# A change to a kernel

A Trainium2 kernel in Tile. Each change is traced through the code before it is run; then its result is given, and at the end why.

## The inputs

The reference program's inputs, by name, type and shape:

~~~text
L0_attn_u: float32 [4, 2048, 512]
L0_attn_W_omega: float32 [64, 512]
L0_attn_b_omega: float32 [64]
L0_attn_W_zeta: float32 [64, 512]
L0_attn_b_zeta: float32 [64]
L0_attn_W_B: float32 [128, 512]
L0_attn_b_B: float32 [128]
L0_attn_C: float32 [512, 128]
L0_attn_D_mat: float32 [512, 512]
L0_ffn_W_r: float32 [512, 512]
L0_ffn_W_k: float32 [512, 512]
L0_ffn_W_v: float32 [512, 512]
L0_ffn_mu_r: float32 [512]
L0_ffn_mu_k: float32 [512]
L0_c: float32 [4, 512]
L0_wmod: float32 [512, 3072]
~~~

## The kernel

This version passes the check below. Parts that the changes do not touch are left out, as marked.

~~~python
from contextlib import ExitStack
import concourse.bass as bass
import concourse.tile as tile
from concourse import mybir
from concourse.bass import ts
from concourse.masks import make_identity
from concourse._compat import with_exitstack
F32 = mybir.dt.float32
AF = mybir.ActivationFunctionType
ALU = mybir.AluOpType
PSUM = bass.MemoryType.PSUM
DRAM = bass.MemoryType.DRAM
# ... lines 13 to 17 left out
P = 128
B, T, D, M = 4, 2048, 512, 64
KC = D // P
W = 256
NT = W // P
Q = B // 2
L = 8
NB = T // W
NCH = W // L
QC = Q * NCH
SA, CM, CA, SB, CB = range(5)
class Unit:
    def __init__(self, i):
        self.s, self.b = divmod(i, B)
        self.t0 = self.s * W
        self.tag = f"{self.s}_{self.b}"
@with_exitstack
def adaln_layer_kernel(ctx: ExitStack, tc: tile.TileContext, x, x_t, c_t, wmod, w_gate, w_b, b_gate, b_f, c_mat, d_mat,
                       d_t, w_r, w_k, w_v, mu_r, mu_k, out):
    nc = tc.nc
    const = ctx.enter_context(tc.tile_pool(name="const", bufs=1))
    dram = ctx.enter_context(tc.tile_pool(name="dram", bufs=1, space=DRAM))
# ... lines 40 to 45 left out
    mod_by_piece = const.tile([P, KC, 5, B], F32, name="mod")
    mod = mod_by_piece.rearrange("p k i b -> p i k b")
    gb = const.tile([P, KC, B], F32, name="gb")
    d0 = const.tile([P, B, D], F32, name="d0")
    cg = const.tile([P, B, D], F32, name="cg")
    dg = const.tile([P, B, KC, D], F32, name="dg")
    wgb = const.tile([P, B, KC, 4 * M], F32, name="wgb")
    wvb = const.tile([P, B, KC, D], F32, name="wvb")
    bias = const.tile([P, 2, B], F32, name="bias")
# ... lines 55 to 59 left out
    wr = const.tile([P, KC, D], F32, name="wr")
    wk = const.tile([P, KC, D], F32, name="wk")
# ... lines 62 to 65 left out
    ga = const.tile([P, KC, B], F32, name="ga")
# ... lines 67 to 69 left out
    carow = const.tile([B, D], F32, name="carow")
    pmean = const.tile([P, KC, 2 * B], F32, name="pmean")
    ct = const.tile([P, KC, B], F32, name="ct")
    sig = const.tile([P, KC, B], F32, name="sig")
    st = const.tile([P, KC, B], F32, name="st")
    p1 = ctx.enter_context(tc.tile_pool(name="p1", bufs=1))
    p2 = ctx.enter_context(tc.tile_pool(name="p2", bufs=2))
    p3 = ctx.enter_context(tc.tile_pool(name="p3", bufs=3))
    ps1 = ctx.enter_context(tc.tile_pool(name="ps1", bufs=1, space=PSUM))
    ps2 = ctx.enter_context(tc.tile_pool(name="ps2", bufs=2, space=PSUM))
    ps3 = ctx.enter_context(tc.tile_pool(name="ps3", bufs=3, space=PSUM))
    def room_transposed(u):
        return p3.tile([P, KC, W], F32, tag="xt", name=f"xt_{u.tag}")
    def load_transposed(u, t, queue=nc.sync):
        for n in range(NT):
            queue.dma_start(t[:, :, ts(n, P)], x_t[u.b, u.t0 // P + n])
    def load_natural(u, t, queue=nc.sync):
        queue.dma_start(t, x[u.b, u.t0 : u.t0 + W, :].rearrange("(n p) d -> p n d", p=P))
    def pick(dst, row, b, stop=True):
        nc.tensor.matmul(dst, ident[:B, b : b + 1].broadcast_to([B, P]), row, start=True, stop=stop)
    def tile_stats(src, mv, name):
        stats = p2.tile([P, 6], F32, tag="stats", name=f"stats_{name}")
# ... lines 92 to 116 stand in the diff
            self.r = rs[:, unit.b, unit.t0 // P : unit.t0 // P + NT]
        def load(self):
            self.xs = []
            for n in range(NT):
                t = p3.tile([P, D], F32, tag="xs", name=f"xs_{self.u.tag}_{n}")
                nc.sync.dma_start(t, x[self.u.b, self.u.t0 + n * P : self.u.t0 + (n + 1) * P, :])
                self.xs.append(t)
        def norm_dve(self):
            tag = self.u.tag
            mv = p2.tile([P, NT, 2], F32, tag="mv", name=f"mv_a{tag}")
            for n in range(NT):
                tile_stats(self.xs[n], mv[:, n, :], f"a{tag}_{n}")
            var = p2.tile([P, NT], F32, tag="var", name=f"var_{tag}")
            nc.vector.tensor_scalar_add(var, mv[:, :, 1], EPS)
            nc.gpsimd.tensor_tensor(self.r, var, neg_half, ALU.pow)
        def norm(self, junk=False):
            tag = self.u.tag
            mean = p2.tile([P, NT], F32, tag="nmean", name=f"nmean_{tag}")
            var = p2.tile([P, NT], F32, tag="var", name=f"var_{tag}")
            to = self.xs
            if junk:
                t = p1.tile([P, 2, W], F32, tag="g", name=f"junk_{tag}")
                to = [t.rearrange("p i w -> p (i w)")] * NT
            for n, (t, src) in enumerate(zip(to, self.xs)):
                nc.scalar.activation(t, src, AF.Identity, scale=-1.0 / D, accum_out=mean[:, n : n + 1])
            for n, (t, src) in enumerate(zip(to, self.xs)):
                nc.scalar.activation(
                    t, src if junk else t, AF.Square, scale=1.0 if junk else -float(D), bias=mean[:, n : n + 1],
                    accum_out=var[:, n : n + 1],
                )
            nc.gpsimd.tensor_scalar(var, var, 1.0 / D, EPS, ALU.mult, ALU.add)
            nc.gpsimd.tensor_tensor(self.r, var, neg_half, ALU.pow)
        def send(self, queue=nc.sync):
            self.row = dram.tile([W], F32, tag=f"st{self.u.tag}", name=f"st_{self.u.tag}")
            queue.dma_start(self.row.rearrange("(n p) -> p n", p=P), self.r)
        def load_t(self):
            self.xt = room_transposed(self.u)
            load_transposed(self.u, self.xt)
        def spread(self, queue=nc.sync):
            self.bc = p2.tile([P, W], F32, tag="bc", name=f"bc_{self.u.tag}")
            queue.dma_start(self.bc, self.row.unsqueeze(0).broadcast_to([P, W]))
        def diagonal(self, room):
            self.diag = room
            for n in range(NT):
                nc.vector.tensor_scalar_mul(self.diag[:, ts(n, P)], ident, self.r[:, n : n + 1])
        def spread_now(self):
            self.bc = p2.tile([P, W], F32, tag="bc", name=f"bc_{self.u.tag}")
            pb = ps3.tile([P, W], F32, tag="px", name=f"pb_{self.u.tag}")
            for n in range(NT):
                nc.tensor.matmul(pb[:, ts(n, P)], ones, self.diag[:, ts(n, P)], start=True, stop=True)
            nc.scalar.copy(self.bc, pb)
        def project(self, pg=None):
            u = self.u
            b = u.b
            self.pg = pg or ps1.tile([P, 2, W], F32, tag="pg", name=f"pg_{u.tag}")
            for i in range(2):
                for k in range(KC):
# ... lines 174 to 206 stand in the diff
            nc.scalar.activation(t, t, AF.Ln, bias=1.0)
        def soften(lo, hi):
            t = env["t"][:, lo:hi]
            o, z = (pre[:, j].rearrange("p l q c -> p (l q c)")[:, lo:hi] for j in range(2))
            nc.vector.scalar_tensor_tensor(o, o, 0.0, t, ALU.max, ALU.add)
            nc.vector.tensor_scalar(o, o, OMEGA_MIN, OMEGA_MAX, ALU.max, ALU.min)
            nc.vector.scalar_tensor_tensor(o, o, DT, o, ALU.mult, ALU.mult)
            nc.vector.tensor_scalar(t, o, DT, 1.0, ALU.mult, ALU.add)
            nc.vector.scalar_tensor_tensor(z, z, 1.0, t, ALU.add, ALU.mult)
            nc.vector.reciprocal(z, z)
        def at(kind, l):
            return pre[:, kind, l].rearrange("p q c -> p (q c)")
        def both(l):
            return f[:, :, l].rearrange("p i q c -> p i (q c)")
        cols = []
        def chunk_step(l):
# ... lines 223 to 229 stand in the diff
                nc.vector.tensor_scalar_mul(new[:, 1, 0], al, DT)
                nc.vector.scalar_tensor_tensor(new[:, 0, 1], al, -1.0, gl, ALU.mult, ALU.mult)
                cols.append(new)
                return
            prev = cols[-1]
            uv = place(p1, "uv", f"uv{l}", 6 * qc, 6 * QC).rearrange("p (i j n) -> p i j n", i=2, j=3)
            gv = place(p1, "gv", f"gv{l}", 3 * qc, 3 * QC).rearrange("p (j n) -> p j n", j=3)
            nc.vector.tensor_mul(
                uv.rearrange("p i j n -> p (i j) n"),
                prev.rearrange("p i j n -> p (i j) n"),
                al.unsqueeze(1).broadcast_to([P, 6, qc]),
            )
            nc.vector.tensor_mul(gv, uv[:, 1], gl.unsqueeze(1).broadcast_to([P, 3, qc]))
# ... lines 243 to 247 left out
        def join(v):
# ... lines 249 to 251 left out
            n = qc >> (v + 1)
            early, late = low[:, :, :, :, 0], low[:, :, :, :, 1]
            up, tmp = (
                place(p1, tag, f"{tag}_{v}", 6 * n, width).rearrange("p (i j n) -> p i j n", i=2, j=3)
                for tag, width in ((f"up{v}", 6 * (QC >> (v + 1))), ("uptmp", 3 * QC))
            )
            for i, dst in enumerate((up, tmp)):
                nc.vector.tensor_mul(
                    dst,
# ... lines 261 to 269 left out
            levels.append(up)
        def apply(dst, m, state, n):
            pr = place(p1, "pr", f"pr{len(levels)}", 4 * n, 2 * QC).rearrange("p (i j n) -> p i j n", i=2, j=2)
            nc.vector.tensor_mul(pr, m[:, :, 0:2], state.unsqueeze(1).broadcast_to([P, 2, 2, n]))
            nc.vector.tensor_add(pr[:, :, 0, :], pr[:, :, 0, :], pr[:, :, 1, :])
            nc.vector.tensor_add(dst, pr[:, :, 0, :], m[:, :, 2])
# ... lines 276 to 282 stand in the diff
            m = levels.pop().rearrange("p i j (n two) -> p i j n two", two=2)[:, :, :, :, 0]
            n = qc >> (len(levels) + 1)
            step = qc // n
            by = env["sts"].rearrange("p i (n r) -> p i n r", r=step)
            apply(by[:, :, :, step // 2], m, by[:, :, :, 0], n)
        def state_step(l):
            prev = env["sts"] if l == 0 else both(l - 1)
            now = both(l)
            uv, uf = (
                place(p1, tag, f"{tag}_{l}", 2 * qc, 2 * QC).rearrange("p (i n) -> p i n", i=2) for tag in ("uv2", "uf2")
            )
            gv = place(p1, "gv2", f"gv2_{l}", qc, QC)
            nc.vector.tensor_mul(uv, prev, at(1, l).unsqueeze(1).broadcast_to([P, 2, qc]))
            nc.vector.tensor_mul(gv, uv[:, 1], at(0, l))
            nc.vector.tensor_add(uf, uv, now)
# ... lines 298 to 321 stand in the diff
        def __init__(self, unit):
            self.u, self.tag = unit, f"c{unit.tag}"
        def room(self):
            self.x = p3.tile([P, NT, D], F32, tag="x", name=f"x_{self.u.tag}")
        def load(self):
            u = self.u
            if not hasattr(self, "x"):
                self.room()
                load_natural(u, self.x)
            if not hasattr(self, "h"):
                self.h = room_transposed(u)
                load_transposed(u, self.h)
        def shift(self):
            xt = self.x
            nc.gpsimd.tensor_tensor(xt, xt, d0[:, self.u.b, :].unsqueeze(1).broadcast_to([P, NT, D]), ALU.add)
        def direct(self, n):
            u = self.u
            pd = ps3.tile([P, D], F32, tag="px", name=f"pd_{self.tag}_{n}")
            for k in range(KC):
                nc.tensor.matmul(pd, self.h[:, k, ts(n, P)], dg[:, u.b, k, :], start=(k == 0), stop=(k == KC - 1))
            return pd
        def add_direct(self, n, pd):
            u, xt = self.u, self.x[:, n, :]
            r = rs[:, u.b, u.t0 // P + n : u.t0 // P + n + 1]
            nc.vector.scalar_tensor_tensor(xt, pd, r, xt, ALU.mult, ALU.add)
        def products(self):
            self.pd = [self.direct(n) for n in range(NT)]
        def add_products(self):
            for n in range(NT):
                self.add_direct(n, self.pd[n])
        pd = None
        row = None
        def rows(self, n):
            pc = ps3.tile([P, D], F32, tag="px", name=f"pc_{self.tag}_{n}")
            if self.row is not None:
                pick(pc, self.row, self.u.b, stop=False)
            return pc
        def states(self, n, pc):
            u = self.u
            nc.tensor.matmul(pc, y_of[u.s][:, u.b, ts(n, P)], cg[:, u.b, :], start=(self.row is None), stop=True)
        def attend(self, between):
            xt = self.x
            mv = p2.tile([P, NT, 2], F32, tag="mv", name=f"mv_{self.tag}")
            pcs = None
            if self.pd is not None:
                pcs = [self.rows(n) for n in range(NT)]
            for n in range(NT):
                pd = self.direct(n) if self.pd is None else None
                pc = pcs[n] if pcs else self.rows(n)
# ... lines 371 to 388 left out
        def mix(self, between):
            xn, b = self.xn, self.u.b
            mixed = self.mixed = p1.tile([P, 2, KC, W], F32, tag="mixed", name=f"mixed_{self.tag}")
# ... lines 392 to 399 left out
            for g in range(KC // 2):
                pt = ps2.tile([P, 2, W], F32, tag="pt", name=f"pt_{self.tag}_{g}")
# ... lines 402 to 405 left out
            for i in (1, 0):
                for k in (0, 2, 1, 3):
                    pt, m = pts[k // 2][:, k % 2, :], mixed[:, i, k, :]
# ... lines 409 to 419 left out
        def key(self):
            mixed = self.mixed
            act = self.act = p1.tile([P, KC, W], F32, tag="act", name=f"act_{self.tag}")
            for e in range(KC // 2):
                pk = ps2.tile([P, 2, W], F32, tag="pm", name=f"pk_{self.tag}_{e}")
# ... lines 425 to 433 left out
        def receptance(self):
            mixed = self.mixed
            self.r = []
            for n in range(NT):
                pr = ps2.tile([P, D], F32, tag="pm", name=f"pr_{self.tag}_{n}")
                for k in range(KC):
                    nc.tensor.matmul(pr, mixed[:, 0, k, ts(n, P)], wr[:, k, :], start=(k == 0), stop=(k == KC - 1))
                r = p2.tile([P, D], F32, tag="r", name=f"r_{self.tag}_{n}")
                nc.scalar.activation(r, pr, AF.Sigmoid)
                self.r.append(r)
        def value(self, between):
            act, xt, u = self.act, self.x, self.u
            for n in range(NT):
                pv = ps2.tile([P, D], F32, tag="pm", name=f"pv_{self.tag}_{n}")
                for k in range(KC):
                    nc.tensor.matmul(pv, act[:, k, ts(n, P)], wvb[:, u.b, k, :], start=(k == 0), stop=(k == KC - 1))
                r = self.r[n]
                nc.vector.tensor_mul(r, pv, r)
                nc.vector.tensor_add(r, r, xt[:, n, :])
                nc.sync.dma_start(out[u.b, u.t0 + n * P : u.t0 + (n + 1) * P, :], r)
                if n == 0:
                    between()
    fin = [Finish(Unit(i)) for i in range(NB * B)]
    gts = [Gates(Unit(i)) for i in range(NB * B)]
    def wmod_to(dst, j, pieces=1):
# ... lines 459 to 464 left out
        return dst
    def weights_to(dst, src, queue):
        queue.dma_start(dst, src.rearrange("(k p) n -> p k n", p=P))
    side = []
    def take(budget):
        if side and side[0] is None:
            side.pop(0)
        while side and side[0] is not None and budget > 0:
            f, cost = side.pop(0)
            f()
            budget -= cost
    for f in fin[:3]:
        f.room()
    for i in (0, 2, 1):
        gts[i].xt = room_transposed(gts[i].u)
    fin[0].h, fin[1].h = gts[0].xt, gts[1].xt
    for i in range(3):
        gts[i].xs = [fin[i].x[:, n, :] for n in range(NT)]
    def load_both(i):
        load_natural(gts[i].u, fin[i].x)
        load_transposed(gts[i].u, gts[i].xt)
    wraw = p1.tile([P, KC, 2, 2 * M], F32, tag="xn", name="wraw")
    mixed_room = p1.tile([P, 2, KC, W], F32, tag="mixed", name="dt_room")
    dt = mixed_room.rearrange("p i k w -> p (i k w)").rearrange("p (k n) -> p k n", k=KC)
    dn, wn = wr, wvb[:, 3]
    room = p2.tile([P, B, W], F32, tag="y", name="room").rearrange("p b w -> p (b w)")
    cn = room[:, :D].rearrange("p (k n) -> p k n", k=KC)
    d0row = room[:B, D:]
    nc.sync.dma_start(ct, c_t.rearrange("(k p) b -> p k b", p=P))
    wm_ca = wmod_to(wvb[:, 0], 1, pieces=4)
    for i, src in enumerate((w_gate, w_b)):
        weights_to(wraw[:, :, i, :], src, nc.scalar)
    nc.vector.memset(ones, 1.0)
    nc.vector.memset(neg_half, -0.5)
    nc.vector.memset(start, 0.0)
    nc.scalar.activation(sig, ct, AF.Sigmoid)
    nc.vector.tensor_mul(st, ct, sig)
    nc.scalar.dma_start(bcol[:, 0], b_gate.rearrange("j m -> (j m)"))
    nc.scalar.dma_start(bcol[:, 1], b_f.rearrange("j m -> (j m)"))
# ... lines 504 to 522 stand in the diff
    def turned(row, name):
        n = row.shape[0]
        pt = ps2.tile([P, KC, n], F32, tag="pt", name=f"cols_{name}")
        for k in range(KC):
            nc.tensor.transpose(pt[:, k, :], row[:, ts(k, P)], ident[:n, :n])
        return pt
    def gate_cols(dst, pt, name):
        raw, sgn = (const.tile([P, KC, B], F32, name=f"{kind}{name}") for kind in ("raw", "sgn"))
        nc.scalar.copy(raw, pt)
        nc.gpsimd.tensor_scalar(sgn, raw, 0.0, 2.0, ALU.is_ge, ALU.mult)
        nc.gpsimd.tensor_scalar(sgn, sgn, 1.0, 0.0, ALU.subtract, ALU.add)
        nc.gpsimd.tensor_tensor(dst, raw, sgn, ALU.mult)
        nc.gpsimd.tensor_scalar(dst, dst, GATE_MIN, 0.0, ALU.max, ALU.add)
        nc.gpsimd.tensor_tensor(dst, dst, sgn, ALU.mult)
    def shared_products(b):
        pw = ps2.tile([P, 4 * M], F32, tag="pm", name=f"pw{b}")
        for k in range(KC):
            nc.tensor.matmul(
                pw, mod[:, CM, k, b : b + 1].broadcast_to([P, P]), wraw[:, k].rearrange("p i n -> p (i n)"),
                start=(k == 0), stop=(k == KC - 1),
            )
        return pw
    def shared_weights(b, pw):
        for k in range(KC):
            nc.vector.scalar_tensor_tensor(
# ... lines 548 to 555 stand in the diff
        nc.vector.tensor_mul(dg[:, b], dn, pc.unsqueeze(1).broadcast_to([P, KC, D]))
# ... lines 557 to 562 stand in the diff
                if self.shift is None:
                    nc.scalar.mul(a, self.src[:, e, :], self.scale[:, e, b : b + 1])
                else:
                    nc.scalar.activation(
                        a, self.src[:, e, :], AF.Identity, scale=self.scale[:, e, b : b + 1],
                        bias=self.shift[:, e, b : b + 1],
# ... lines 569 to 582 stand in the diff
            self.b = b
            self.nat = cg[:, b, :].rearrange("p (k n) -> p k n", k=KC)
        def rows(self):
            for e in range(KC):
                nc.scalar.mul(self.nat[:, e, :], cn[:, e, :], ga[:, e, self.b : self.b + 1])
        def turn(self):
            self.pt = ps3.tile([P, D], F32, tag="px", name=f"turn_c{self.b}")
            for e in range(KC):
                nc.tensor.transpose(self.pt[:, ts(e, P)], self.nat[:, e, :], ident)
        def keep(self):
            nc.scalar.copy(cg[:, self.b, :], self.pt)
    def shift_factors():
        nc.gpsimd.tensor_scalar(omus, mus, -1.0, 1.0, ALU.mult, ALU.add)
        nc.gpsimd.tensor_scalar(musm, mus, 1.0, 0.0, ALU.subtract, ALU.add)
        for b in range(B):
            scale = mod[:, CB, :, b].unsqueeze(1).broadcast_to([P, 2, KC])
            shift = mod[:, SB, :, b].unsqueeze(1).broadcast_to([P, 2, KC])
            nc.gpsimd.tensor_tensor(now_f[:, b], mus, scale, ALU.mult)
            nc.gpsimd.tensor_tensor(prev_f[:, b], omus, scale, ALU.mult)
# ... lines 602 to 608 stand in the diff
    nc.scalar.activation(spare, neg_half[:, :1], AF.Exp)
# ... lines 610 to 742 stand in the diff
        gts[j].deliver()
    def turn(*jobs):
        for t in jobs:
            t.turn()
            t.keep()
    def rows(*jobs):
        for t in jobs:
            t.rows()
    def norm_send(j):
        gts[j].norm()
        gts[j].send()
# ... lines 754 to 846 stand in the diff
            if i + 2 < len(fin):
                fin[i + 2].load()
            if i + 10 < len(gts):
                gts[i + 10].load()
            f.key()
            if i + 9 < len(gts):
                norm_send(i + 9)
            if at == B - 2:
                left = sum(e[1] for e in side if e)
                a, a2, b_, c = 0.45 * left, 0.11 * left, 0.33 * left, 0.11 * left
            else:
                a, a2, b_, c = 5.5, 1.2, 4.0, 1.2
            take(a)
            if ahead:
                ahead.attend(lambda: take(a2))
            take(b_)
            f.receptance()
            if ahead:
                ahead.mix(fin[i + 2].shift if i + 2 < len(fin) else lambda: None)
            if i + 9 < len(gts):
                gts[i + 9].load_t()
                gts[i + 9].spread()
            if i + 8 < len(gts):
                gates(i + 8)
            f.value(lambda: take(c))
        if at == B - 1 and i + 8 < len(gts):
            assert not side
            side += scan(i // B + 2)
            take(0.1)
_OUT = ((B, T, D), "float32")
# ... lines 877 to 913 left out
~~~

## The check

Each version is built for the chip and then run in the instruction-level simulator with its race detector on. The run must end, and the outputs must be finite and agree with the reference within bounds. A version can fail by a data race, a semaphore race, a deadlock, NaN or inf, wrong values, a read of memory that it has not written, or a refusal by the build. The simulator fills memory that was never written with NaN and refuses most reads of bytes that still belong to an earlier tile. Tile gives a tile its slot at its first write; tiles of one tag take their slots in the order in which the code first writes them, while other ready work may be reordered; a deadlock over slots is found when the kernel is built. The race detector takes semaphore waits and drains, with what follows from them, as order. Queue order serves between TensorE's matmuls and transposes, except in the row-tile case below; on another engine it does not order a compute instruction's write after an earlier compute instruction's read, whatever the distance. It also counts as data races, when nothing orders them, two engines on one PSUM bank and 32-partition quadrant, reads included; two matmuls from different row tiles of one tiling mode into one bank and quadrant; and two Pool instructions in which different Q7 cores both read or both write the same 16 partitions, the cores being counted from each operand's start partition. A wait on an engine's compute instruction covers its earlier compute instructions. Most reads of SBUF or PSUM bytes last written under another tensor's name are refused, padding included.

## Change 1, to the kernel above

~~~diff
--- before.py
+++ after.py
@@ -92,25 +92,19 @@
         nc.vector.bn_stats(stats, src)
         nc.vector.bn_aggr(mv, stats)
     y_of = {}
-    class Part:
-        def __init__(self, s, q0, nq, pre, f):
-            self.s, self.q0, self.nq, self.qc = s, q0, nq, nq * NCH
+    class Block:
+        def __init__(self, s):
             self.pre, self.f = (
-                t.rearrange("p (j l q c) -> p j l q c", j=2, l=L, q=nq) for t in (pre, f)
+                p2.tile([P, 2 * L * QC], F32, tag=tag, name=f"{tag}_{s}").rearrange(
+                    "p (j l q c) -> p j l q c", j=2, l=L, q=Q
+                )
+                for tag in ("pre", "f")
             )
-            self.tag = f"{s}_{q0}"
-    parts_of = {}
-    def part(s, q):
-        if s not in parts_of:
-            pre, f = (
-                p2.tile([P, 2 * L * QC], F32, tag=tag, name=f"{tag}_{s}") for tag in ("pre", "f")
-            )
-            if s == 0:
-                n = 2 * L * NCH
-                parts_of[s] = [Part(s, h, 1, pre[:, ts(h, n)], f[:, ts(h, n)]) for h in range(Q)]
-            else:
-                parts_of[s] = [Part(s, 0, Q, pre, f)] * Q
-        return parts_of[s][q]
+    blocks = {}
+    def block(s):
+        if s not in blocks:
+            blocks[s] = Block(s)
+        return blocks[s]
     class Gates:
         def __init__(self, unit):
             self.u = unit
@@ -174,33 +168,31 @@
                     nc.tensor.matmul(
                         self.pg[:, i, :], wgb[:, b, k, ts(i, P)], self.xt[:, k, :], start=(k == 0), stop=(k == KC - 1)
                     )
-        def multiply(self):
-            self.g = p1.tile([P, 2, W], F32, tag="g", name=f"g_{self.u.tag}")
+        def multiply(self, tag="g"):
+            self.g = p1.tile([P, 2, W], F32, tag=tag, name=f"g_{self.u.tag}")
             nc.vector.tensor_mul(self.g, self.pg, self.bc.unsqueeze(1).broadcast_to([P, 2, W]))
         def deliver(self, share=False):
             u, g = self.u, self.g
             s, b = u.s, u.b
             q, hs = b // 2, slice((b % 2) * M, (b % 2) * M + M)
-            to = part(s, q)
+            to = block(s)
             for i, dst in enumerate((to.pre, to.f)):
                 for j in range(2):
                     src = slice(j * M, j * M + M)
-                    there = dst[hs, j, :, q - to.q0, :].rearrange("p l c -> p c l")
+                    there = dst[hs, j, :, q, :].rearrange("p l c -> p c l")
                     here = g[src, i, :].rearrange("p (c l) -> p c l", l=L)
                     if share and i == 1:
                         nc.vector.tensor_scalar_add(there, here, bias[src, i, b : b + 1])
                     else:
                         nc.scalar.activation(there, here, AF.Identity, bias=bias[src, i, b : b + 1])
-    def scan(s, q=0):
-        to = part(s, q)
-        pre, f, nq, qc = to.pre, to.f, to.nq, to.qc
-        n_soft = nq * W
+    def scan(s):
+        pre, f, nq, qc = block(s).pre, block(s).f, Q, QC
         env = {}
         def place(pool, tag, name, n, width):
-            return pool.tile([P, width], F32, tag=tag, name=f"{name}_{to.tag}")[:, :n]
+            return pool.tile([P, width], F32, tag=tag, name=f"{name}_{s}")[:, :n]
         def soften_act():
             o, z = (pre[:, j].rearrange("p l q c -> p (l q c)") for j in range(2))
-            t = env["t"] = place(p1, "soft", "soft", n_soft, Q * W)
+            t = env["t"] = place(p1, "soft", "soft", Q * W, Q * W)
             nc.scalar.activation(t, o, AF.Abs)
             nc.scalar.activation(t, t, AF.Exp, scale=-1.0)
             nc.scalar.activation(z, z, AF.Exp)
@@ -223,7 +215,7 @@
             new = place(p2, "new", f"new{l}", 6 * qc, 6 * QC).rearrange("p (i j n) -> p i j n", i=2, j=3)
             gl, al = at(0, l), at(1, l)
             if l == 0:
-                copy = nc.vector.tensor_copy if s == 0 else nc.scalar.copy
+                copy = nc.vector.tensor_copy if s < 2 else nc.scalar.copy
                 copy(new[:, 0, 0], al)
                 copy(new[:, 1, 1], al)
                 copy(new[:, :, 2], both(0))
@@ -276,7 +268,7 @@
         def fall_start():
             sts = env["sts"] = place(p1, "sts", "sts", 2 * qc, 2 * QC).rearrange("p (i n) -> p i n", i=2)
             sc = sts.rearrange("p i (q c) -> p i q c", q=nq)
-            state = start[:, :, to.q0 : to.q0 + nq]
+            state = start
             nc.vector.tensor_copy(sc[:, :, :, 0], state)
             apply(state, levels.pop(), sc[:, :, :, 0], nq)
         def fall():
@@ -298,24 +290,22 @@
             nc.vector.tensor_sub(now[:, 0], uf[:, 0], gv)
             nc.vector.scalar_tensor_tensor(now[:, 1], uv[:, 0], DT, uf[:, 1], ALU.mult, ALU.add)
         def by_batch():
-            if s not in y_of:
-                y_of[s] = p2.tile([P, B, W], F32, tag="y", name=f"y_{s}")
-            for q in range(nq):
+            y_of[s] = p2.tile([P, B, W], F32, tag="y", name=f"y_{s}")
+            for q in range(Q):
                 t = [pre[:, i].rearrange("p l q c -> p (l q c)")[:, ts(q, W)] for i in range(2)]
                 for i in range(2):
                     nc.scalar.copy(t[i].rearrange("p (c l) -> p l c", l=L), f[:, i, :, q, :])
                 for r in range(2):
                     for i in range(2):
-                        nc.sync.dma_start(y_of[s][ts(i, M), 2 * (to.q0 + q) + r, :], t[i][ts(r, M), :])
+                        nc.sync.dma_start(y_of[s][ts(i, M), 2 * q + r, :], t[i][ts(r, M), :])
         depth = NCH.bit_length() - 1
-        part_cost = 1.0 if nq == Q else 0.58
         steps = (
             [(lambda h=h: soften(h * W, (h + 1) * W), 3.5) for h in range(nq)]
-            + [(lambda l=l: chunk_step(l), (1.8 if l else 0.7) * part_cost) for l in range(L)]
-            + [(lambda v=v: join(v), 1.0 * part_cost) for v in range(depth)]
-            + [(fall_start, 0.8 * part_cost)]
-            + [(fall, 0.6 * part_cost) for v in range(depth)]
-            + [(lambda l=l: state_step(l), 1.25 * part_cost) for l in range(L)]
+            + [(lambda l=l: chunk_step(l), (1.8 if l else 0.7)) for l in range(L)]
+            + [(lambda v=v: join(v), 1.0) for v in range(depth)]
+            + [(fall_start, 0.8)]
+            + [(fall, 0.6) for v in range(depth)]
+            + [(lambda l=l: state_step(l), 1.25) for l in range(L)]
         )
         return [(soften_act, 0), None] + steps + [None, (by_batch, 0)]
     class Finish:
@@ -504,19 +494,24 @@
     for i, mu in enumerate((mu_r, mu_k)):
         nc.scalar.dma_start(mus[:, i, :], mu.rearrange("(k p) -> p k", p=P))
     load_natural(gts[0].u, fin[0].x)
+    load_transposed(gts[0].u, gts[0].xt)
     wm_sa = wmod_to(wvb[:, 1], 0)
-    load_transposed(gts[0].u, gts[0].xt)
     load_both(1)
+    load_natural(gts[2].u, fin[2].x)
+    gts[3].load()
+    load_transposed(gts[2].u, gts[2].xt)
+    gts[3].xt = p1.tile([P, KC, W], F32, tag="act", name="xt_3")
+    load_transposed(gts[3].u, gts[3].xt)
     weights_to(dn, d_mat, nc.sync)
     weights_to(dt, d_t, nc.sync)
     wm_ga = wmod_to(wvb[:, 2], 2)
-    def rows_of(left, right, n, name):
-        pr = ps2.tile([P, D], F32, tag="pm", name=f"rows_{name}")
+    def rows_of(left, right, n, name, room=(ps2, "pm")):
+        pr = room[0].tile([P, D], F32, tag=room[1], name=f"rows_{name}")
         for k in range(KC):
             nc.tensor.matmul(pr[:n, :], left(k), right[:, k, :], start=(k == 0), stop=(k == KC - 1))
         return pr[:n, :]
-    def mod_rows(wm, name, to=None, plus=0.0):
-        pr = rows_of(lambda k: st[:, k, :], wm, B, name)
+    def mod_rows(wm, name, to=None, plus=0.0, room=(ps2, "pm")):
+        pr = rows_of(lambda k: st[:, k, :], wm, B, name, room)
         row = p2.tile([P, D], F32, tag="r", name=f"row_{name}")[:B, :] if to is None else to
         nc.scalar.activation(row, pr, AF.Identity, bias=plus)
         return row
@@ -548,8 +543,8 @@
                 wgb[:, b, k, :], wraw[:, k].rearrange("p i n -> p (i n)"), mod[:, CA, k, b : b + 1], pw,
                 ALU.mult, ALU.subtract,
             )
-    def scale_rows(b):
-        pc = ps3.tile([P, D], F32, tag="px", name=f"pca{b}")
+    def scale_rows(b, room=(ps3, "px")):
+        pc = room[0].tile([P, D], F32, tag=room[1], name=f"pca{b}")
         pick(pc, carow, b)
         return pc
     def d_scaled(b, pc):
@@ -557,6 +552,7 @@
     class Turn:
         def __init__(self, dst, src, scale, b, shift=None, name=""):
             self.dst, self.src, self.scale, self.b, self.shift, self.name = dst, src, scale, b, shift, name
+            self.room = (ps2, "pm") if name == "d" and b < 2 else (ps3, "px")
         def rows(self):
             for e in range(KC):
                 a, b = self.dst[:, e, :], self.b
@@ -569,14 +565,14 @@
                     )
         def turn(self):
             self.pts = [
-                ps2.tile([P, D], F32, tag="pt" if k < 2 else "pm", name=f"turn_{self.name}{self.b}_{k}")
-                for k in range(KC)
+                pool.tile([P, D], F32, tag=tag, name=f"turn_{self.name}{self.b}_{k}")
+                for k, (pool, tag) in enumerate([(ps2, "pt")] * 2 + [self.room] * 2)
             ]
             for k, pt in enumerate(self.pts):
                 for e in range(KC):
                     nc.tensor.transpose(pt[:, ts(e, P)], self.dst[:, e, ts(k, P)], ident)
         def keep(self):
-            for k in (2, 3, 0, 1):
+            for k in (2, 3, 0, 1) if self.name == "d" and self.b < 2 else range(KC):
                 nc.scalar.copy(self.dst[:, k, :], self.pts[k])
     class TurnC:
         def __init__(self, b):
@@ -602,7 +598,7 @@
             nc.gpsimd.tensor_tensor(first_f[:, b], musm, shift, ALU.mult)
     def shift_rows():
         for b in range(B):
-            pr = ps3.tile([P, D], F32, tag="px", name=f"pd0_{b}")
+            pr = ps2.tile([P, D], F32, tag="pt", name=f"pd0_{b}")
             pick(pr, d0row, b)
             nc.scalar.copy(d0[:, b, :], pr)
     mod_rows(wm_ca, "ca", carow, 1.0)
@@ -610,133 +606,140 @@
     pt = turned(carow, "ca")
     nc.vector.tensor_copy(mod[:, CA], pt)
     nc.vector.tensor_scalar_mul(mod[:, CM], mod[:, CA], 1.0 / D)
+    px, pm = (ps3, "px"), (ps2, "pm")
     gts[0].norm_dve()
     pws = [shared_products(b) for b in range(2)]
     shared_weights(0, pws[0])
     gts[0].diagonal(cg[:, 0, :W])
+    gts[1].norm_dve()
+    gts[0].spread_now()
+    gts[0].project()
+    shared_weights(1, pws[1])
+    gts[1].diagonal(cg[:, 1, :W])
+    pws = [shared_products(2)]
+    gts[0].multiply()
+    gts[1].spread_now()
+    gts[1].project(ps3.tile([P, 2, W], F32, tag="px", name="pg_1"))
+    gts[2].norm_dve()
+    shared_weights(2, pws[0])
+    pws = [shared_products(3)]
+    gts[2].diagonal(cg[:, 2, :W])
+    gts[1].multiply("soft")
     row = mod_rows(wm_sa, "sa")
-    shared_weights(1, pws[1])
-    gts[0].spread_now()
-    load_natural(gts[2].u, fin[2].x)
-    load_transposed(gts[2].u, gts[2].xt)
     wm_gb = wmod_to(wvb[:, 0], 5)
     weights_to(cn, c_mat, nc.sync)
     wm_cb = wmod_to(wvb[:, 1], 4)
-    gts[3].load()
-    gts[3].xt = p1.tile([P, KC, W], F32, tag="act", name="xt_3")
-    load_transposed(gts[3].u, gts[3].xt)
-    gts[0].project()
-    gts[1].norm_dve()
-    gts[1].diagonal(cg[:, 1, :W])
+    shared_weights(3, pws[0])
+    gts[3].norm_dve()
+    gts[2].spread_now()
+    gts[2].project()
     nc.vector.tensor_copy(mod[:, SA], turned(row, "sa"))
     pb = ps2.tile([P, 2, B], F32, tag="pt", name="pbias")
     for i in range(2):
         for k in range(KC):
             nc.tensor.matmul(pb[:, i, :], wraw[:, k, i, :], mod[:, SA, k, :], start=(k == 0), stop=(k == KC - 1))
-    gts[0].multiply()
+    gts[3].diagonal(cg[:, 3, :W])
     nc.vector.tensor_add(bias, pb, bcol.unsqueeze(2).broadcast_to([P, 2, B]))
-    gts[1].spread_now()
     gts[0].deliver(share=True)
-    gts[1].project(ps3.tile([P, 2, W], F32, tag="px", name="pg_1"))
-    pcs = [scale_rows(b) for b in range(2)]
-    pw = shared_products(2)
-    shared_weights(2, pw)
-    d_scaled(0, pcs[0])
-    gts[1].multiply()
+    gts[3].spread_now()
     gts[1].deliver(share=True)
-    side += scan(0, 0)
+    gts[2].multiply()
+    gts[2].deliver(share=True)
+    gts[3].project(ps3.tile([P, 2, W], F32, tag="px", name="pg_3"))
+    gts[3].multiply("soft")
+    gts[3].deliver(share=True)
+    pcas = [scale_rows(b) for b in range(2)]
+    side += scan(0)
     take(0.1)
+    for b in range(2):
+        d_scaled(b, pcas[b])
+    gts[4].load()
     weights_to(wk, w_k, nc.sync)
-    weights_to(wn, w_v, nc.sync)
-    d_scaled(1, pcs[1])
-    gts[2].norm_dve()
-    gts[2].send(nc.gpsimd)
     take(100)
     pr = rows_of(lambda k: mod_by_piece[:, k, SA : CM + 1, :].rearrange("p i b -> p (i b)"), dt, 2 * B, "mean")
-    row = p2.tile([P, D], F32, tag="r", name="row_mean")[: 2 * B, :]
-    nc.scalar.copy(row, pr)
+    rowm = p2.tile([P, D], F32, tag="r", name="row_mean")[: 2 * B, :]
+    nc.scalar.copy(rowm, pr)
     rowa = mod_rows(wm_ga, "ga")
     wm_sb = wmod_to(wvb[:, 2], 3)
-    ptm = turned(row, "mean")
-    nc.scalar.copy(pmean, ptm)
-    pta = turned(rowa, "ga")
-    gate_cols(ga, pta, "a")
+    nc.scalar.copy(pmean, turned(rowm, "mean"))
+    gate_cols(ga, turned(rowa, "ga"), "a")
     nc.gpsimd.tensor_tensor(d0c, pmean[:, :, :B], ga, ALU.mult)
     nc.gpsimd.tensor_tensor(off, pmean[:, :, B:], ga, ALU.mult)
     nc.gpsimd.tensor_scalar(off, off, -1.0, 0.0, ALU.mult, ALU.add)
     turn_d = [Turn(dg[:, b], dg[:, b], ga, b, off, "d") for b in range(B)]
     turn_c = [TurnC(b) for b in range(B)]
     turn_v = [Turn(wvb[:, b], wn, gb, b, None, "v") for b in range(B)]
-    row = mod_rows(wm_gb, "gb")
-    gts[3].norm()
-    gts[3].send(nc.gpsimd)
+    xs67 = p1.tile([P, 4, D], F32, tag="mixed", name="xs67")
+    gts[4].norm()
+    gts[4].send(nc.gpsimd)
+    rowb = mod_rows(wm_gb, "gb", room=px)
     turn_d[0].rows()
-    gate_cols(gb, turned(row, "gb"), "b")
-    row = mod_rows(wm_cb, "cb")
-    turn_c[0].rows()
-    nc.scalar.activation(mod[:, CB], turned(row, "cb"), AF.Identity, bias=1.0)
-    turn_d[0].turn()
-    turn_d[0].keep()
-    turn_c[0].turn()
-    turn_c[0].keep()
+    rowc = mod_rows(wm_cb, "cb", room=px)
+    gts[5].load()
     xt45 = wvb[:, 1].rearrange("p k d -> p (k d)").rearrange("p (i k w) -> p i k w", i=2, k=KC)
-    gts[4].load()
     for i in (4, 5):
         gts[i].xt = xt45[:, i - 4]
         load_transposed(gts[i].u, gts[i].xt)
-    row = mod_rows(wm_sb, "sb")
-    turn_d[1].rows()
-    turn_c[1].rows()
-    nc.scalar.copy(mod[:, SB], turned(row, "sb"))
-    shift_factors()
-    gts[2].spread(nc.gpsimd)
-    gts[3].spread(nc.gpsimd)
+    for i in (6, 7):
+        gts[i].xs = [xs67[:, NT * (i - 6) + n, :] for n in range(NT)]
+        load_natural(gts[i].u, xs67[:, NT * (i - 6) : NT * (i - 5), :])
+    gate_cols(gb, turned(rowb, "gb"), "b")
+    nc.scalar.activation(mod[:, CB], turned(rowc, "cb"), AF.Identity, bias=1.0)
     pr = ps2.tile([P, D], F32, tag="pt", name="pd0row")
     for e in range(KC):
         nc.tensor.transpose(pr[:B, ts(e, P)], d0c[:, e, :], ident)
     nc.scalar.copy(d0row, pr[:B, :])
-    for f in fin[:B]:
-        f.row = d0row
+    turn_d[0].turn()
+    turn_d[0].keep()
+    row = mod_rows(wm_sb, "sb", room=px)
+    xt67 = wvb[:, 2].rearrange("p k d -> p (k d)").rearrange("p (i k w) -> p i k w", i=2, k=KC)
+    for i in (6, 7):
+        gts[i].xt = xt67[:, i - 6]
+        load_transposed(gts[i].u, gts[i].xt)
+    turn_c[0].rows()
+    turn_c[0].turn()
+    turn_c[0].keep()
+    gts[4].spread(nc.gpsimd)
+    turn_d[1].rows()
+    nc.scalar.copy(mod[:, SB], turned(row, "sb"))
+    shift_factors()
+    gts[5].norm()
+    gts[5].send(nc.gpsimd)
     fin[0].products()
     turn_d[1].turn()
     turn_d[1].keep()
+    turn_c[1].rows()
+    gts[4].project()
+    pcas = [scale_rows(b, pm) for b in range(2, B)]
     turn_c[1].turn()
     turn_c[1].keep()
+    shift_rows()
+    gts[5].spread(nc.gpsimd)
+    take(1)
+    fin[0].add_products()
+    for n in range(NT):
+        nc.vector.tensor_add(fin[0].x[:, n, :], fin[0].x[:, n, :], d0[:, 0, :])
+    d_scaled(2, pcas[0])
+    gts[6].norm()
+    gts[6].send(nc.gpsimd)
+    fin[0].attend(lambda: None)
+    d_scaled(3, pcas[1])
+    weights_to(wr, w_r, nc.sync)
+    weights_to(wn, w_v, nc.sync)
+    gts[5].project(ps3.tile([P, 2, W], F32, tag="px", name="pg_5"))
+    gts[4].multiply()
+    gts[7].norm()
+    gts[7].send(nc.gpsimd)
+    gts[6].spread(nc.gpsimd)
+    fin[0].mix(fin[1].shift)
+    gts[8].load_t()
+    gts[4].deliver(share=True)
+    gts[5].multiply()
+    gts[5].deliver(share=True)
+    gts[7].spread(nc.gpsimd)
     turn_v[0].rows()
-    gts[4].norm()
-    gts[4].send(nc.gpsimd)
-    turn_v[0].turn()
-    turn_v[0].keep()
-    pw = shared_products(3)
-    gts[2].project()
-    take(1)
-    gts[5].load()
-    gts[5].norm()
-    gts[5].send(nc.gpsimd)
-    fin[0].add_products()
-    shared_weights(3, pw)
-    gts[2].multiply()
-    d_scaled(2, scale_rows(2))
-    fin[0].attend(lambda: None)
-    gts[2].deliver()
-    gts[4].spread(nc.gpsimd)
-    gts[3].project()
-    gts[3].multiply()
-    gts[5].spread(nc.gpsimd)
-    d_scaled(3, scale_rows(3))
-    weights_to(wr, w_r, nc.sync)
-    xt67 = wvb[:, 2].rearrange("p k d -> p (k d)").rearrange("p (i k w) -> p i k w", i=2, k=KC)
-    gts[6].load()
-    for i in (6, 7):
-        gts[i].xt = xt67[:, i - 6]
-        load_transposed(gts[i].u, gts[i].xt)
-    fin[0].mix(lambda: None)
-    gts[4].project()
-    gts[3].deliver()
-    side += scan(0, 1)
-    take(0.1)
-    gts[4].multiply()
-    gts[4].deliver()
+    gts[8].load()
+    gts[9].load()
     def gates(j):
         gts[j].project()
         gts[j].multiply()
@@ -754,93 +757,49 @@
     for i, f in enumerate(fin):
         at = i % B
         ahead = fin[i + 1] if i + 1 < len(fin) else None
-        if i == 0:
-            fin[2].load()
+        if i < 4:
+            if i == 3:
+                take(100)
+            fin[i + 2].load()
+            gts[i + 10].load()
             f.key()
+            if i < 2:
+                rows(turn_d[i + 2], turn_c[i + 2])
+            if i == 0:
+                gts[6].project()
+                gts[6].multiply()
+                gts[6].deliver(share=True)
+            else:
+                norm_send(i + 9)
+            if i == 3:
+                gates(11)
             take(6)
-            gates(5)
-            gts[6].norm()
-            gts[6].send(nc.gpsimd)
-            gts[7].load()
-            take(1.5)
-            ahead.attend(lambda: take(0.6))
-            take(5)
+            ahead.attend(lambda: take(1.2 if i == 0 else 2))
+            turn(turn_v[i])
+            if i == 0:
+                gts[7].project()
+                gts[7].multiply()
+                gts[7].deliver(share=True)
+                gts[8].norm_dve()
+                gts[8].send()
+                gts[8].spread()
+                gts[9].norm_dve()
+                gts[9].send()
+                side += scan(1)
+                take(0.1)
+            if i == 1:
+                gates(9)
+            take(2.5 if i == 0 else 5)
             f.receptance()
-            ahead.mix(lambda: None)
-            gts[6].spread(nc.gpsimd)
-            gts[7].norm()
-            gts[7].send(nc.gpsimd)
-            rows(turn_d[2], turn_c[2])
-            f.value(lambda: take(4))
-            turn(turn_d[2], turn_c[2])
-            rows(turn_v[1])
-            gts[8].load()
-        elif i == 1:
-            take(100)
-            fin[3].load()
-            gts[8].load_t()
-            f.key()
-            take(1)
-            gates(6)
-            turn(turn_v[1])
-            norm_send(8)
-            gts[9].load()
-            ahead.attend(lambda: None)
-            gts[7].spread(nc.gpsimd)
-            shift_rows()
-            f.receptance()
-            ahead.mix(lambda: None)
-            gts[9].load_t()
-            gates(7)
-            gts[8].spread()
-            norm_send(9)
-            gts[10].load()
-            side += scan(1)
-            take(0.1)
-            rows(turn_d[3], turn_c[3])
-            f.value(lambda: None)
-            turn(turn_d[3], turn_c[3])
-            rows(turn_v[2])
-        elif i == 2:
-            f.key()
-            gates(8)
-            gts[9].spread()
-            turn(turn_v[2])
-            norm_send(10)
-            gts[11].load()
-            take(5.5)
-            ahead.attend(lambda: take(1.2))
-            take(5)
-            fin[4].load()
-            gts[10].load_t()
-            f.receptance()
-            ahead.mix(fin[4].shift)
-            gates(9)
-            gts[10].spread()
-            norm_send(11)
-            gts[12].load()
-            gts[11].load_t()
-            rows(turn_v[3])
-            f.value(lambda: take(4))
-        elif i == 3:
-            take(100)
-            f.key()
-            gates(10)
-            gts[11].spread()
-            turn(turn_v[3])
-            norm_send(12)
-            gts[13].load()
-            take(1)
-            f.receptance()
-            ahead.products()
-            gates(11)
-            ahead.add_products()
-            f.value(lambda: None)
-            ahead.attend(lambda: None)
-            fin[5].load()
-            ahead.mix(fin[5].shift)
-            gts[12].load_t()
-            gts[12].spread()
+            ahead.mix(fin[i + 2].shift)
+            gts[i + 9].load_t()
+            gts[i + 9].spread()
+            if i < 3:
+                turn_v[i + 1].rows()
+            f.value(lambda: take(3 if i == 0 else 4))
+            if i < 2:
+                turn(turn_d[i + 2], turn_c[i + 2])
+                gates(8 if i == 0 else 10)
         else:
             if at == B - 1:
                 take(100)
~~~

### Trace

1. Hunks in order.
 - `Part` becomes `Block`: tags `pre`/`f` in p2, same 1024 fp32 width, both q halves in one view.
 - `multiply` takes a tag. `deliver` drops `q - to.q0`. `scan(s)` always covers Q=2 with qc=64.
 - `copy` is on VectorE for s<2; `state = start`; `by_batch` makes `y_{s}` itself; step costs change.
 - Loads of units 2 and 3 move early.
 - `rows_of`, `mod_rows` and `scale_rows` take a PSUM room.
 - `Turn` uses `px` except for d with b<2. `shift_rows` uses `pt`.
 - The prologue is rewritten: `xs67` in tag `mixed`, `pg_1`/`pg_3`/`pg_5` in `px`, `soft` used for g.
 - Loop trips 0 to 3 are merged into one branch.

2. Block shapes. `dst[hs, j, :, q, :]` is [64, 8, 32], turned to `p c l`; `here` is [64, 32, 8]. They match. `start` was sliced `[:, :, to.q0 : to.q0 + nq]` beside `sc[:, :, :, 0]`, which is [128, 2, 2] at nq=2. Part 1 took q0=1, so `start` has at least two q columns, and s≥1 took 0:2. Its exact shape is in a line left out. `memset(start, 0.0)` writes it before use.

3. Does `scan(0)` run before its data? It follows deliver of 0, 1, 2 and 3, each after `tensor_add(bias, ...)`. `take(0.1)` runs `soften_act` and stops at None; `take(100)` runs all steps; `take(1)` pops None and runs `by_batch`. `fin[0].attend` comes after, so `y_of[0]` exists.

4. `soft` with bufs=1: [P,2,W] is 512 fp32, and soft is Q*W = 512. Its first writes are g_1, g_3 and soft_0. g_1 ends at `gts[1].deliver`, before `gts[3].multiply("soft")`; g_3 ends before `scan(0)`. Tag `g` takes g_0, then g_2 after `gts[0].deliver`, then g_4, then g_5 after `gts[4].deliver`. No cycle.

5. `bc` with bufs=2. bc2 follows g0's multiply and bc3 follows g1's. bc6 is written after `gts[4].multiply()`, bc7 after `gts[5].multiply()`, bc8 and bc9 after multiplies 6 and 7. bc10 on trip 1 follows gates(8), bc11 follows gates(9), bc12 follows gates(10) and (11). At most two are live.

6. PSUM has pg 1, pt 2, pm 2 and px 3, 8 banks in all.
 - px order is pb_0, pb_1, pg_1, pb_2, pb_3, pg_3, pca0, pca1. pg_3 is read by its multiply before the pca pair, and the pair by `d_scaled`.
 - Next are gb, cb, sb and turn_c0, each copied out. `fin[0].products()` then holds two and turn_c1 takes the third.
 - pm: pca2 and pca3 are held across `shift_rows`, which now uses pt. pca2 is freed before attend, pca3 right after.
 - Could attend need two pm slots? Lines 371 to 388 are left out. The printed part uses px only, and nothing printed shows such a need.
 - On trip 0, turn_v[0] takes two pt and two px after attend; `keep` copies all four.

7. `xt` with bufs=3. First writes are unit 0, 1, 2, then gts8, fin2.h and gts9. gts[2].xt ends at its project and fin[0].h at products, so gts8 and fin2.h get slots. gts9 follows fin[1].attend. On trip 1, fin3.h is written with fin2.h and gts9 live: three. gts10 comes after attend of 2 and gates(9). On trip 3, fin4.h, gts11 and fin5.h are live: three. gts12 follows gates(11).

8. `xs` with bufs=3 and two tiles per unit is the suspicious one. `gts[8].load()`, `gts[9].load()` and, on trip 0, `gts[10].load()` are written before `gts[8].norm_dve()`: six tiles for three slots.
 - xs_9_1 waits for bn_stats of xs_8_0. xs_10_0 waits for xs_8_1, and xs_10_1 for xs_9_0.
 - Can the sync queue, stopped at xs_9_1, block what feeds those bn_stats? They need only xs_8 tiles, issued earlier.
 - VectorE work before them needs wk, wn, y_0, xt67, bc6, bc7 and fin[1] data, all issued earlier.
 - `gts[9].norm_dve()` does not read the DRAM row of unit 8, so the sends and spread queued later close no loop. The output stores come later still. There is a delay but no cycle.

9. `xs67` in `mixed` with bufs=1: 4*512 = 2048 fp32, the same as 2*4*256. The previous tile `dt_room` is last read by `rows_of(... dt ...)`, before the load. The readers are norm of 6 and 7, both before `fin[0].mix`. Norm writes it in place, under the same name. `act` holds xt_3 until `gts[3].project`, before the first key.

10. Weight rooms.
 - wvb[:,0] is wm_ca, wm_gb, then turn_v[0]. wvb[:,1] is wm_sa, wm_cb (read by rowc), xt45 (projects 4 and 5), then turn_v[1].rows on trip 0.
 - wvb[:,2] is wm_ga, wm_sb, xt67, with projects 6 and 7 on trip 0 and turn_v[2].rows on trip 1.
 - wvb[:,3] is wn, loaded before turn_v[0].rows and overwritten on trip 2 by turn_v[3], its last reader.
 - dn lives in wr; `weights_to(wr, w_r)` follows `d_scaled(3, ...)`.

11. The d0 term. `f.row = d0row` is gone, so `rows` skips pick and `states` uses start=True, which sets up its own bank. Is d0 added exactly once? Unit 0 takes it through the two new `tensor_add`s after `shift_rows()`, both inputs starting at partition 0. Units 1 and 2 take it through `fin[1].shift` and `fin[2].shift`; trips 1, 2 and 3 do 3, 4 and 5; trip 4 does 6. `norm_dve` does not overwrite fin[0..2].x, so the inputs are intact.

12. d and c turns. turn_d[2] and turn_c[2] end on trip 0 and fin[2] attends on trip 1; the pair for 3 ends on trip 1, read on trip 2. cn and d0row live in the `y` tile `room`, whose last reader is turn_c[3].rows on trip 1.

13. `scan(1)` starts after units 4 to 7 are delivered. Two softens run on trip 0. Trip 1 runs 8 chunks, 5 joins, fall_start and one fall. Trip 2 runs four falls and 3+2+3 state steps, and `take(4)` in value pops None and runs `by_batch`. y_1 takes the slot of `room`, and fin[4] reads it on trip 3. `assert not side` holds. scan(2) finds gates 8, 10, 9 and 11 done. block(2) is first written at gates(8), after block(0) ended.

14. Hand-over to trip 4: gts 13 is loaded, 12 normed, transposed and spread, fin[5] loaded and shifted, fin[4] attended and mixed. That is what the else branch reads.

15. Weighing. No printed line leaves a read without its writer, a tag over-full in a cycle, or an operand the engines refuse. The riskiest new access is the run of six `xs` first writes into three slots; it is closed by `gts[8].norm_dve()` and `gts[9].norm_dve()`, which need nothing behind the blocked loads. The remaining doubt is PSUM use in attend's unprinted lines. A pass is the forecast.

Verdict before the run: it passes the check (chance of passing: 83 in 100).

### Result

The version passed the check. It also gave the right result on a Trainium2 chip.

## Why change 1 passed

A near version deadlocked:

~~~text
DeadlockException: Deadlock detected!
Tile g_0_1_297 (needed by I-298, InstTensorTensor from kernel.py::173) is waiting for a slot of tag 'g' of pool 'p1' (bufs=1); all of that tag's slots are held by g_0_0_241.
Tile xs_1_0_1_380 (needed by I-381, InstDMACopy from kernel.py::116) is waiting for a slot of tag 'xs' of pool 'p3' (bufs=3); all of that tag's slots are held by xs_0_3_0_149, xs_0_3_1_151, xs_1_0_0_378.
If the tiles on a line above must be live at the same time, raise bufs= for their tag or give some of them another tag.
  line 863, in kernel: with _tile.TileContext(nc) as tc:
~~~

From that version to this one (the hunks that bear on the fault; 5 others are left out):

~~~diff
--- before.py
+++ after.py
@@ -169,6 +169,6 @@
                         self.pg[:, i, :], wgb[:, b, k, ts(i, P)], self.xt[:, k, :], start=(k == 0), stop=(k == KC - 1)
                     )
-        def multiply(self):
-            self.g = p1.tile([P, 2, W], F32, tag="g", name=f"g_{self.u.tag}")
+        def multiply(self, tag="g"):
+            self.g = p1.tile([P, 2, W], F32, tag=tag, name=f"g_{self.u.tag}")
             nc.vector.tensor_mul(self.g, self.pg, self.bc.unsqueeze(1).broadcast_to([P, 2, W]))
         def deliver(self, share=False):
@@ -612,19 +612,26 @@
     shared_weights(0, pws[0])
     gts[0].diagonal(cg[:, 0, :W])
+    gts[1].norm_dve()
     gts[0].spread_now()
     gts[0].project()
-    gts[1].norm_dve()
-    row = mod_rows(wm_sa, "sa")
     shared_weights(1, pws[1])
     gts[1].diagonal(cg[:, 1, :W])
+    pws = [shared_products(2)]
+    gts[0].multiply()
+    gts[1].spread_now()
+    gts[1].project(ps3.tile([P, 2, W], F32, tag="px", name="pg_1"))
+    gts[2].norm_dve()
+    shared_weights(2, pws[0])
+    pws = [shared_products(3)]
+    gts[2].diagonal(cg[:, 2, :W])
+    gts[1].multiply("soft")
+    row = mod_rows(wm_sa, "sa")
     wm_gb = wmod_to(wvb[:, 0], 5)
     weights_to(cn, c_mat, nc.sync)
     wm_cb = wmod_to(wvb[:, 1], 4)
-    gts[0].multiply()
-    gts[1].spread_now()
-    gts[1].project(ps3.tile([P, 2, W], F32, tag="px", name="pg_1"))
-    pws = [shared_products(2)]
-    gts[2].norm_dve()
-    shared_weights(2, pws[0])
+    shared_weights(3, pws[0])
+    gts[3].norm_dve()
+    gts[2].spread_now()
+    gts[2].project()
     nc.vector.tensor_copy(mod[:, SA], turned(row, "sa"))
     pb = ps2.tile([P, 2, B], F32, tag="pt", name="pbias")
@@ -632,22 +639,15 @@
         for k in range(KC):
             nc.tensor.matmul(pb[:, i, :], wraw[:, k, i, :], mod[:, SA, k, :], start=(k == 0), stop=(k == KC - 1))
-    pws += [shared_products(3)]
+    gts[3].diagonal(cg[:, 3, :W])
     nc.vector.tensor_add(bias, pb, bcol.unsqueeze(2).broadcast_to([P, 2, B]))
-    gts[1].multiply()
     gts[0].deliver(share=True)
-    gts[2].diagonal(cg[:, 2, :W])
-    shared_weights(3, pws[1])
+    gts[3].spread_now()
     gts[1].deliver(share=True)
-    gts[2].spread_now()
-    gts[2].project()
-    gts[3].norm_dve()
-    gts[3].diagonal(cg[:, 3, :W])
-    gts[3].spread_now()
     gts[2].multiply()
     gts[2].deliver(share=True)
     gts[3].project(ps3.tile([P, 2, W], F32, tag="px", name="pg_3"))
+    gts[3].multiply("soft")
+    gts[3].deliver(share=True)
     pcas = [scale_rows(b) for b in range(2)]
-    gts[3].multiply()
-    gts[3].deliver(share=True)
     side += scan(0)
     take(0.1)
@@ -670,76 +670,74 @@
     turn_c = [TurnC(b) for b in range(B)]
     turn_v = [Turn(wvb[:, b], wn, gb, b, None, "v") for b in range(B)]
-    rowb = mod_rows(wm_gb, "gb", room=px)
-    rowc = mod_rows(wm_cb, "cb", room=px)
+    xs67 = p1.tile([P, 4, D], F32, tag="mixed", name="xs67")
     gts[4].norm()
     gts[4].send(nc.gpsimd)
+    rowb = mod_rows(wm_gb, "gb", room=px)
     turn_d[0].rows()
+    rowc = mod_rows(wm_cb, "cb", room=px)
+    gts[5].load()
+    xt45 = wvb[:, 1].rearrange("p k d -> p (k d)").rearrange("p (i k w) -> p i k w", i=2, k=KC)
+    for i in (4, 5):
+        gts[i].xt = xt45[:, i - 4]
+        load_transposed(gts[i].u, gts[i].xt)
+    for i in (6, 7):
+        gts[i].xs = [xs67[:, NT * (i - 6) + n, :] for n in range(NT)]
+        load_natural(gts[i].u, xs67[:, NT * (i - 6) : NT * (i - 5), :])
+    gate_cols(gb, turned(rowb, "gb"), "b")
+    nc.scalar.activation(mod[:, CB], turned(rowc, "cb"), AF.Identity, bias=1.0)
     pr = ps2.tile([P, D], F32, tag="pt", name="pd0row")
     for e in range(KC):
         nc.tensor.transpose(pr[:B, ts(e, P)], d0c[:, e, :], ident)
     nc.scalar.copy(d0row, pr[:B, :])
-    gate_cols(gb, turned(rowb, "gb"), "b")
     turn_d[0].turn()
-    nc.scalar.activation(mod[:, CB], turned(rowc, "cb"), AF.Identity, bias=1.0)
-    xt45 = wvb[:, 1].rearrange("p k d -> p (k d)").rearrange("p (i k w) -> p i k w", i=2, k=KC)
-    for i in (4, 5):
-        gts[i].xt = xt45[:, i - 4]
+    turn_d[0].keep()
+    row = mod_rows(wm_sb, "sb", room=px)
+    xt67 = wvb[:, 2].rearrange("p k d -> p (k d)").rearrange("p (i k w) -> p i k w", i=2, k=KC)
+    for i in (6, 7):
+        gts[i].xt = xt67[:, i - 6]
         load_transposed(gts[i].u, gts[i].xt)
-    gts[5].load()
-    weights_to(wn, w_v, nc.sync)
-    turn_d[0].keep()
     turn_c[0].rows()
-    row = mod_rows(wm_sb, "sb")
     turn_c[0].turn()
     turn_c[0].keep()
-    fin[0].row = d0row
-    fin[0].products()
     gts[4].spread(nc.gpsimd)
     turn_d[1].rows()
     nc.scalar.copy(mod[:, SB], turned(row, "sb"))
     shift_factors()
+    gts[5].norm()
+    gts[5].send(nc.gpsimd)
+    fin[0].products()
     turn_d[1].turn()
     turn_d[1].keep()
     turn_c[1].rows()
+    gts[4].project()
+    pcas = [scale_rows(b, pm) for b in range(2, B)]
     turn_c[1].turn()
     turn_c[1].keep()
-    gts[5].norm()
-    gts[5].send(nc.gpsimd)
-    xt67 = wvb[:, 2].rearrange("p k d -> p (k d)").rearrange("p (i k w) -> p i k w", i=2, k=KC)
-    gts[6].load()
-    for i in (6, 7):
-        gts[i].xt = xt67[:, i - 6]
-        load_transposed(gts[i].u, gts[i].xt)
-    gts[4].project()
-    pcas = [scale_rows(b, pm) for b in range(2, B)]
+    shift_rows()
+    gts[5].spread(nc.gpsimd)
     take(1)
-    gts[4].multiply()
     fin[0].add_products()
+    for n in range(NT):
+        nc.vector.tensor_add(fin[0].x[:, n, :], fin[0].x[:, n, :], d0[:, 0, :])
     d_scaled(2, pcas[0])
+    gts[6].norm()
+    gts[6].send(nc.gpsimd)
+    fin[0].attend(lambda: None)
     d_scaled(3, pcas[1])
     weights_to(wr, w_r, nc.sync)
-    shift_rows()
-    fin[0].attend(lambda: None)
-    gts[5].spread(nc.gpsimd)
-    gts[5].project()
-    fin[0].mix(fin[1].shift)
-    gts[5].multiply()
-    gts[8].load_t()
-    gts[4].deliver()
-    turn_v[0].rows()
-    gts[5].deliver()
-    gts[6].norm()
-    gts[6].send(nc.gpsimd)
-    gts[7].load()
-    turn_v[0].turn()
-    turn_v[0].keep()
-    gts[6].spread(nc.gpsimd)
+    weights_to(wn, w_v, nc.sync)
+    gts[5].project(ps3.tile([P, 2, W], F32, tag="px", name="pg_5"))
+    gts[4].multiply()
     gts[7].norm()
     gts[7].send(nc.gpsimd)
+    gts[6].spread(nc.gpsimd)
+    fin[0].mix(fin[1].shift)
+    gts[8].load_t()
+    gts[4].deliver(share=True)
+    gts[5].multiply()
+    gts[5].deliver(share=True)
+    gts[7].spread(nc.gpsimd)
+    turn_v[0].rows()
     gts[8].load()
-    gts[7].spread(nc.gpsimd)
-    gts[8].norm()
-    gts[8].send(nc.gpsimd)
-    gts[8].spread(nc.gpsimd)
     gts[9].load()
     def gates(j):
~~~

The easiest break is the one-slot tag `g` in `p1`. `g_0_0` is released only after `gts[0].deliver(share=True)`, which must follow the `bias` add. The change writes unit 1's product before that. The line that keeps it right is `gts[1].multiply("soft")`: it puts `g_0_1` in another tag, and `soft` holds Q*W = 512 fp32, the same as 2*W. The next `g` tile, unit 2's, is first written after `gts[0].deliver(share=True)`.

The near version had `gts[1].multiply()` before `gts[0].deliver(share=True)`, both in tag `g`. The message says this: `g_0_1_297`, needed by the TensorTensor I-298, waits while `g_0_0_241` holds the slot. Half of the deliver's copies are VectorE `tensor_scalar_add`s written behind that multiply, so the release likely waits behind the instruction that needs it. The `xs` line is likely a consequence: `xs_0_3_0` and `xs_0_3_1` are held because VectorE never reaches `gts[3].norm_dve()`.

The rule comes from the message and the checker's stated slot order. The kernel before the change was protected by multiplying unit 1 after unit 0's deliver. The near version also had `gts[5].multiply()` before `gts[4].deliver()`; now the deliver comes first. No run shows that pair failing.

The trace in hindsight. The forecast was right. Step 4 decided it: it lists `g_1`, `g_3` and `soft_0` in tag `soft`, and puts `g_2` and `g_5` after the delivers that free the `g` slot. Recounted: 8 PSUM banks, a scan cost of 39.1 under `take(100)`, and for `scan(1)` two softens on trip 0, then 8 chunks, 5 joins, `fall_start` and one fall, then four falls and 3+2+3 state steps.

Step 15 ranks the `xs` run as the riskiest access, but the near version's run points to the `g` slot; its `xs` line concerns units 3 and 4. Steps 2 and 6 rested on left-out lines (the shape of `start`, PSUM use in `attend`), and step 13 assumes that `attend` calls `between` once. The pass settles the first two.

To carry over. When a multiply is moved ahead of an earlier unit's deliver, list the first writes of its one-slot tag, and check that the previous tile's last reader is written before each one or that the new tile has another tag that is free by then.
